# Input row statistics moved from the Vector engine to the Scalar engine for chunks 2 and up, with the job tables and the Pool/Vector tile split retimed

A Trainium2 kernel in raw Bass, reviewed for correctness before it was run.

## The reference

~~~python
import numpy as np
import jax
import jax.numpy as jnp
def _softmax(x, axis=-1):
    return jax.nn.softmax(x, axis=axis)
def _gelu(x):
    return jax.nn.gelu(x, approximate=True)
def _silu(x):
    return jax.nn.silu(x)
def _sigmoid(x):
    return jax.nn.sigmoid(x)
def _layernorm(x, axis=-1, eps=1e-05):
    m = jnp.mean(x, axis=axis, keepdims=True)
    v = jnp.var(x, axis=axis, keepdims=True)
    return (x - m) / jnp.sqrt(v + eps)
def _scatter_add(tgt, idx, src, axis=0):
    return tgt.at[idx].add(src)
def _segment_sum(src, seg, n):
    return jax.ops.segment_sum(src, seg, n)
kernel_name = 'mk_seq_preln_d1_jaxref_r4_bf00db'
def setup_inputs(seed: int=0):
    np.random.seed(seed)
    _w = jnp.asarray
    def _L0_attn_setup():
        import jax, jax.numpy as jnp
        import numpy as np
        D_MODEL = 256
        EXPAND = 2
        D_INNER = EXPAND * D_MODEL
        D_STATE = 16
        D_CONV = 4
        DT_RANK = D_INNER
        BATCH, SEQ = (2, 256)
        EPS = 1e-05
        def _rmsnorm(x, w):
            var = jnp.mean(jnp.square(x), axis=-1, keepdims=True)
            return x * jax.lax.rsqrt(var + EPS) * w
        def _forward(x, rms_w, W_in, conv_w, conv_b, W_x, W_dt, A_log, W_out):
            B, L, _ = x.shape
            residual = x
            xn = _rmsnorm(x, rms_w)
            xr = xn @ W_in
            xs, res = jnp.split(xr, 2, axis=-1)
            xc = jnp.transpose(xs, (0, 2, 1))
            xc = jnp.pad(xc, ((0, 0), (0, 0), (D_CONV - 1, 0)))
            xc = jax.lax.conv_general_dilated(xc, conv_w, window_strides=(1,), padding='VALID', dimension_numbers=('NCH', 'OIH', 'NCH'), feature_group_count=D_INNER)
            xc = xc + conv_b[None, :, None]
            xs = jax.nn.silu(jnp.transpose(xc, (0, 2, 1)))
            x_ssm = xs @ W_x
            dt, Bm, Cm = jnp.split(x_ssm, [D_INNER, D_INNER + D_STATE], axis=-1)
            dt = jax.nn.softplus(dt @ W_dt)
            A = -jnp.exp(A_log)
            A_disc = jnp.exp(A[None, None] * dt[..., None])
            Bx = dt[..., None] * Bm[:, :, None, :] * xs[..., None]
            def step(h, inp):
                Ad_t, Bx_t, C_t = inp
                h = Ad_t * h + Bx_t
                y = jnp.einsum('bdn,bn->bd', h, C_t)
                return (h, y)
            h0 = jnp.zeros((B, D_INNER, D_STATE), xs.dtype)
            _, ys = jax.lax.scan(step, h0, (jnp.transpose(A_disc, (1, 0, 2, 3)), jnp.transpose(Bx, (1, 0, 2, 3)), jnp.transpose(Cm, (1, 0, 2))))
            y = jnp.transpose(ys, (1, 0, 2))
            y = y * jax.nn.silu(res)
            out = y @ W_out
            return residual + out
        key = jax.random.key(seed)
        ks = jax.random.split(key, 9)
        s = 0.02
        return {'x': jax.random.normal(ks[0], (BATCH, SEQ, D_MODEL), jnp.float32), 'rms_w': jnp.ones((D_MODEL,), jnp.float32), 'W_in': jax.random.normal(ks[1], (D_MODEL, 2 * D_INNER), jnp.float32) * s, 'conv_w': jax.random.normal(ks[2], (D_INNER, 1, D_CONV), jnp.float32) * 0.2, 'conv_b': jax.random.normal(ks[3], (D_INNER,), jnp.float32) * 0.02, 'W_x': jax.random.normal(ks[4], (D_INNER, DT_RANK + 2 * D_STATE), jnp.float32) * s, 'W_dt': jax.random.normal(ks[5], (DT_RANK, D_INNER), jnp.float32) * s, 'A_log': jax.random.normal(ks[6], (D_INNER, D_STATE), jnp.float32), 'W_out': jax.random.normal(ks[7], (D_INNER, D_MODEL), jnp.float32) * s}
    _L0_attn_in = _L0_attn_setup()
    def _L0_ffn_setup():
        import jax, jax.numpy as jnp
        import numpy as np
        D_MODEL = 256
        D_FF = 704
        N_EXPERTS = 8
        key = jax.random.key(seed)
        k_in, k1, k2, k3 = jax.random.split(key, 4)
        scale = 0.02
        inputs = jax.random.normal(k_in, (4, N_EXPERTS * 512, D_MODEL), dtype=jnp.float32)
        w1 = jax.random.normal(k1, (N_EXPERTS, D_MODEL, D_FF), dtype=jnp.float32) * scale
        w3 = jax.random.normal(k3, (N_EXPERTS, D_MODEL, D_FF), dtype=jnp.float32) * scale
        w2 = jax.random.normal(k2, (N_EXPERTS, D_FF, D_MODEL), dtype=jnp.float32) * scale
        return {'inputs': inputs, 'w1': w1, 'w3': w3, 'w2': w2}
    _L0_ffn_in = _L0_ffn_setup()
    _d = {'L0_attn_x': _L0_attn_in['x'], 'L0_attn_rms_w': _L0_attn_in['rms_w'], 'L0_attn_W_in': _L0_attn_in['W_in'], 'L0_attn_conv_w': _L0_attn_in['conv_w'], 'L0_attn_conv_b': _L0_attn_in['conv_b'], 'L0_attn_W_x': _L0_attn_in['W_x'], 'L0_attn_W_dt': _L0_attn_in['W_dt'], 'L0_attn_A_log': _L0_attn_in['A_log'], 'L0_attn_W_out': _L0_attn_in['W_out'], 'L0_ffn_w1': _L0_ffn_in['w1'], 'L0_ffn_w3': _L0_ffn_in['w3'], 'L0_ffn_w2': _L0_ffn_in['w2']}
    _x0 = _d['L0_attn_x']
    _d['L0_attn_x'] = jax.random.normal(jax.random.fold_in(jax.random.key(seed), 1), (1, 4096, 256), dtype=_x0.dtype)
    del _x0
    return _d
def reference(L0_attn_x, L0_attn_rms_w, L0_attn_W_in, L0_attn_conv_w, L0_attn_conv_b, L0_attn_W_x, L0_attn_W_dt, L0_attn_A_log, L0_attn_W_out, L0_ffn_w1, L0_ffn_w3, L0_ffn_w2):
    def _L0_attn_ref(x, rms_w, W_in, conv_w, conv_b, W_x, W_dt, A_log, W_out):
        import jax, jax.numpy as jnp
        import numpy as np
        D_MODEL = 256
        EXPAND = 2
        D_INNER = EXPAND * D_MODEL
        D_STATE = 16
        D_CONV = 4
        DT_RANK = D_INNER
        BATCH, SEQ = (2, 256)
        EPS = 1e-05
        def _rmsnorm(x, w):
            var = jnp.mean(jnp.square(x), axis=-1, keepdims=True)
            return x * jax.lax.rsqrt(var + EPS) * w
        def _forward(x, rms_w, W_in, conv_w, conv_b, W_x, W_dt, A_log, W_out):
            B, L, _ = x.shape
            residual = x
            xn = _rmsnorm(x, rms_w)
            xr = xn @ W_in
            xs, res = jnp.split(xr, 2, axis=-1)
            xc = jnp.transpose(xs, (0, 2, 1))
            xc = jnp.pad(xc, ((0, 0), (0, 0), (D_CONV - 1, 0)))
            xc = jax.lax.conv_general_dilated(xc, conv_w, window_strides=(1,), padding='VALID', dimension_numbers=('NCH', 'OIH', 'NCH'), feature_group_count=D_INNER)
            xc = xc + conv_b[None, :, None]
            xs = jax.nn.silu(jnp.transpose(xc, (0, 2, 1)))
            x_ssm = xs @ W_x
            dt, Bm, Cm = jnp.split(x_ssm, [D_INNER, D_INNER + D_STATE], axis=-1)
            dt = jax.nn.softplus(dt @ W_dt)
            A = -jnp.exp(A_log)
            A_disc = jnp.exp(A[None, None] * dt[..., None])
            Bx = dt[..., None] * Bm[:, :, None, :] * xs[..., None]
            def step(h, inp):
                Ad_t, Bx_t, C_t = inp
                h = Ad_t * h + Bx_t
                y = jnp.einsum('bdn,bn->bd', h, C_t)
                return (h, y)
            h0 = jnp.zeros((B, D_INNER, D_STATE), xs.dtype)
            _, ys = jax.lax.scan(step, h0, (jnp.transpose(A_disc, (1, 0, 2, 3)), jnp.transpose(Bx, (1, 0, 2, 3)), jnp.transpose(Cm, (1, 0, 2))))
            y = jnp.transpose(ys, (1, 0, 2))
            y = y * jax.nn.silu(res)
            out = y @ W_out
            return residual + out
        return _forward(x, rms_w, W_in, conv_w, conv_b, W_x, W_dt, A_log, W_out)
    def _L0_ffn_ref(inputs, w1, w3, w2):
        import jax, jax.numpy as jnp
        import numpy as np
        D_MODEL = 256
        D_FF = 704
        N_EXPERTS = 8
        B, T, D = inputs.shape
        E = w1.shape[0]
        C = T // E
        x = inputs.reshape(B, E, C, D)
        gate = jnp.einsum('becd,edf->becf', x, w1)
        up = jnp.einsum('becd,edf->becf', x, w3)
        h = jax.nn.silu(gate) * up
        out = jnp.einsum('becf,efd->becd', h, w2)
        return out.reshape(B, T, D)
    x = L0_attn_x
    x = x + _L0_attn_ref(_layernorm(x, axis=-1), L0_attn_rms_w, L0_attn_W_in, L0_attn_conv_w, L0_attn_conv_b, L0_attn_W_x, L0_attn_W_dt, L0_attn_A_log, L0_attn_W_out)
    x = x + _L0_ffn_ref(_layernorm(x, axis=-1), L0_ffn_w1, L0_ffn_w3, L0_ffn_w2)
    return x
_drawn_inputs = setup_inputs
def setup_inputs(seed=0):
    import zlib
    import numpy as np
    out = dict(_drawn_inputs(seed))
    spreads = {'L0_attn_rms_w': (1.0, 0.2)}
    factors = {}
    for name, (base, spread) in spreads.items():
        noise = np.random.default_rng([zlib.crc32(name.encode()), seed]).standard_normal(out[name].shape)
        drawn = base * np.exp(spread * noise) if base else spread * noise
        out[name] = jnp.asarray(drawn.astype(out[name].dtype))
    for name, factor in factors.items():
        out[name] = (out[name] * factor).astype(out[name].dtype)
    return out
~~~

## The kernel before

This version passed the check below.

Parts that the change does not touch are left out, as marked.

~~~python
import concourse.bass as bass
from concourse import mybir
from contextlib import ExitStack
f32 = mybir.dt.float32
bf16 = mybir.dt.bfloat16
ALU = mybir.AluOpType
ACT = mybir.ActivationFunctionType
def mamba_moe_layer(nc, x, rms_w, W_in, conv_w, conv_b, W_x, W_dt, A_log, W_out, w1, w3, w2, out):
    T, D = x.shape[1], x.shape[2]
    DI, N = A_log.shape
    TAPS = conv_w.shape[2]
    E, _, FF = w1.shape
    P = 128
    TC = T // E
    NT = TC // P
    KD = D // P
    ND = DI // P
    HALO = TAPS - 1
    NG = 2
    GPD = N // NG
    Q = ND * GPD
    NS = Q * NG
    RING = 4
    HC = 4
    LAG = 3
    AHEAD = 3
    SG = 4
    SQ = SG // NG
    POOL_BU = (1, 4, 7, 10, 11, 14, 17, 18, 21, 22, 23, 24, 27, 29)
    DVE_BU = tuple(q for q in range(Q) if q not in POOL_BU)
    POOL_BU_0 = (1, 2, 6, 8, 12, 13, 18, 19, 22, 23, 28, 30)
    DVE_BU_0 = tuple(q for q in range(Q) if q not in POOL_BU_0)
    FT = FF // P
    FR = FF - FT * P
    W = 2 * N
    assert FR * 2 == P and Q % RING == 0 and Q % HC == 0 and TC == 512 and GPD * NG == N and N % SG == 0
    EPS = 1e-5
    ctx = ExitStack()
    with ctx:
        def sb(name, shape, dt=f32):
            return ctx.enter_context(nc.sbuf_tensor(name, shape, dt))
        def pb(name):
            return ctx.enter_context(nc.psum_tensor(name, [P, TC], f32))
        def sem(name):
            return ctx.enter_context(nc.semaphore(name))
        b_all = sb("b_all", [P, N, TC])
        c_all = sb("c_all", [P, N, TC])
        ring = sb("ring", [P, RING, NG, TC])
        hc = sb("hc", [P, HC, NG, TC])
        dt_ = sb("dt_", [P, ND, TC])
# ... lines 51 to 53 left out
        sres = [sb(f"sres{b}", [P, ND, TC]) for b in range(2)]
        xin = sb("xin", [P, NT, D])
        xT = sb("xT", [P, KD, TC])
        xpre = sb("xpre", [P, ND, HALO + TC])
        hb = sb("hb", [P, FT + 1, TC])
        x1 = sb("x1", [P, NT, D])
        xn2 = xin
        bc_s = hb[0:W, FT, :]
        w_a = sb("w_a", [P, KD * 2 * DI])
# ... lines 63 to 74 left out
        bn = sb("bn", [P, NT, 6])
        mv = sb("mv", [P, NT, 2])
        bn2 = sb("bn2", [P, NT, 6])
        mv2 = sb("mv2", [P, NT, 2])
        st = sb("st", [P, 3, 8, NT])
        st2 = sb("st2", [P, 4, NT])
        consts = sb("consts", [P, 2, NT])
# ... lines 82 to 84 left out
        wc_kept = nc.dram_tensor("wc_kept", [P, ND * DI], f32, kind="Internal")
        bc_kept = nc.dram_tensor("bc_kept", [W, TC], f32, kind="Internal")
# ... lines 87 to 94 left out
        NB = len(gbank)
        PLAN = [
# ... lines 97 to 107 left out
        SETUP = [
# ... lines 109 to 112 left out
        FIRST = [
# ... lines 114 to 123 left out
        LAST = [
# ... lines 125 to 129 left out
        BANKS = {"XT": KD, "OXT": KD}
        WHOLE = ("IN", "CV", "RES", "DT", "GATE", "UP", "TAIL", "YT", "XT", "OXT", "M", "DOWN")
# ... lines 132 to 145 left out
        for i in range(-1, E + 1):
            added = {k: until for _, _, name, k, until in plan(i) if name == "CV"}
            for at, part, name, k, until in plan(i):
                on, of = here(part, i)
                if name == "CV":
                    continue
                for j in range(BANKS.get(name, 1) if on else 0):
                    b = min(range(NB), key=lambda b: out_at[b])
                    made[b] += 1
                    assert name not in ("M", "DOWN") or used[b] in WHOLE
                    used[b] = name
                    PLACE[of, name, k * BANKS.get(name, 1) + j] = b, made[b]
                    out_at[b] = i * Q + until
                    if name == "IN" and i >= 0:
                        made[b] += 1
                        PLACE[of, "CV", k] = b, made[b]
                        out_at[b] = i * Q + added[k]
        full = [sem(f"full{b}") for b in range(NB)]
# ... lines 164 to 188 left out
        def read_out(ins, i, name, k):
            ins.then_inc(free[PLACE[i, name, k][0]], 1)
        class Event:
            def __init__(self, name, number, in_first=None):
                self.sem, self.number = sem("s_" + name), number
                self.in_first = number if in_first is None else in_first
            def wait(self, e, c, j=None):
                if j is None:
                    j = self.in_first if c == 0 else self.number
                n = c * self.number + j + (self.in_first - self.number if c > 0 else 0)
                if n > 0:
                    e.wait_ge(self.sem, n)
            def by(self, ins):
                ins.then_inc(self.sem, 1)
        x_in, x1_in, w13_in, w2_in, stored, win_in, wc_in, bc_out = (Event(n, k) for n, k in (
            ("x_in", 16), ("x1_in", 16), ("w13_in", 64), ("w2_in", 32), ("stored", 16), ("win_in", 16), ("wc_in", 16), ("bc_out", 16)))
        b_in = [Event(f"b_in{g}", 16) for g in range(N // SG)]
        c_in = [Event(f"c_in{g}", 16) for g in range(N // SG)]
        bn_ok = Event("bn_ok", 1)
        stats = Event("stats", 1)
        roots = Event("roots", 5)
        scales = Event("scales", 1)
        xn_ok = Event("xn_ok", NT)
        halo_ok = Event("halo_ok", 1)
        xs_ok = Event("xs_ok", ND)
        soft = Event("soft", 3 * ND)
        u_ok = Event("u_ok", ND)
        ub_ok = Event("ub_ok", ND)
        sr_ok = Event("sr_ok", 1)
        bud_ok = Event("bud_ok", len(DVE_BU), len(DVE_BU_0))
        bup_ok = Event("bup_ok", len(POOL_BU), len(POOL_BU_0))
        e_ok = Event("e_ok", NS)
        h_ok = Event("h_ok", NS)
        st_ok = Event("st_ok", Q // 2)
        ch_ok = Event("ch_ok", Q)
        y_ok = Event("y_ok", Q)
        yv_ok = Event("yv_ok", ND)
        x1a_ok = Event("x1a_ok", NT)
        bn2_ok = Event("bn2_ok", 1)
        stats2 = Event("stats2", 1)
        m_ok = Event("m_ok", NT // 2)
        pre_ok = Event("pre_ok", NT // 2)
        roots2 = Event("roots2", 3)
        scales2 = Event("scales2", 1)
        xn2_ok = Event("xn2_ok", NT)
        silu_ok = Event("silu_ok", 3)
        def before(tiles, q):
            return sum(t < q for t in tiles)
        def pool_bu(c):
            return POOL_BU if c > 0 else POOL_BU_0
        def dve_bu(c):
            return DVE_BU if c > 0 else DVE_BU_0
        def wait_bu(e, c, q):
            if q in pool_bu(c):
                bup_ok.wait(e, c, before(pool_bu(c), q) + 1)
            else:
                bud_ok.wait(e, c, before(dve_bu(c), q) + 1)
        def wait_all_bu(e, c, q):
            bup_ok.wait(e, c, before(pool_bu(c), q))
            bud_ok.wait(e, c, before(dve_bu(c), q))
        def tile_before(c, q, by):
            return (c, q - by) if q >= by else (c - 1, q - by + Q)
        s_small, s_wx_in, s_wdt_in, s_wout_in = sem("s_small"), sem("s_wx_in"), sem("s_wdt_in"), sem("s_wout_in")
        s_id, s_rwl, s_tap = sem("s_id"), sem("s_rwl"), sem("s_tap")
# ... lines 253 to 264 left out
        def summed(c):
            return xin if c == E - 1 else x1
        def normed(c):
            return x1 if c == E - 1 else xn2
        POOL_CONSTS = 10
        spare = (ubank, ybank, *ebank)
        FED = 2
        block = ctx.enter_context(nc.Block())
        def rows(t, c):
            return t[0, bass.ds(c * TC, TC), :].rearrange("(b p) d -> p b d", p=P)
        def run(table, table0, last, group, always=False):
            for i in range(E + 1):
                on = {"next": (has_next(i), i + 2, i), "front": (has_front(i), i + 1, i),
# ... lines 278 to 286 left out
        def _(e):
            def load_x(c):
                e.dma_start(xin[:, :, :], rows(x, c)).then_inc(x_in.sem, 16)
            def load_x1(c):
                e.dma_start(summed(c)[:, :, :], rows(x, c)).then_inc(x1_in.sem, 16)
# ... lines 292 to 307 left out
            def load_b(c, g):
                wait_all_bu(e, c - 1, Q - GPD + SQ * (g + 1))
                bc_out.wait(e, c)
                e.dma_start(b_all[:, SG * g:SG * (g + 1), :], bc_kept[SG * g:SG * (g + 1), :].unsqueeze(0).broadcast_to([P, SG, TC])
                            ).then_inc(b_in[g].sem, 16)
            def load_c(c, g):
                ch_ok.wait(e, c - 1, Q - GPD + SQ * (g + 1))
                e.dma_start(c_all[:, SG * g:SG * (g + 1), :], bc_kept[N + SG * g:N + SG * (g + 1), :].unsqueeze(0).broadcast_to([P, SG, TC])
                            ).then_inc(c_in[g].sem, 16)
# ... lines 317 to 333 left out
            def iteration(i):
# ... lines 335 to 343 left out
                if has_next(i) and i > 0:
                    wait_full(e, i - 1, "XT", KD - 1)
                    wait_full(e, i, "OXT", KD - 1)
                    load_x(i + 2)
                if has_front(i):
# ... lines 349 to 353 left out
                if has_back(i) and i < E:
                    if i == E - 1:
                        wait_full(e, i, "OXT", KD - 1)
                        load_x1(i)
                    wait_full(e, i, "UP", FT - 1)
# ... lines 359 to 387 left out
        def _(e):
# ... lines 389 to 394 left out
            step(e.affine_select(out=ident[:, :], in_=ident[:, :], compare_op=ALU.not_equal, fill=1.0,
                                 base=0, pattern=[[-1, P]], channel_multiplier=1))
            for n, value in enumerate((EPS, EPS * EPS)):
                step(e.memset(consts[:, n, :], value))
            step(e.memset(state[:, :, :], 0.0))
            step(e.memset(st[:, :, :, :], 0.0))
            step(e.memset(taken[:, :], 0.0))
            step(e.memset(hb[W:FR, FT, :], 0.0))
# ... lines 403 to 405 left out
            def front(c, i):
                roots.wait(e, c, 4)
                xn_ok.wait(e, c - 1)
                x1a_ok.wait(e, c - 3)
                mine = st[:, c % 3, :, :]
                scales.by(e.tensor_tensor(mine[:, 3:7:3, :], mine[:, 4:8:3, :], mine[:, 2, :].unsqueeze(1).broadcast_to([P, 2, NT]), ALU.mult))
            def u_of(d):
                def job(c, i):
                    wait_dt(e, c, d)
# ... lines 415 to 418 left out
            def bu(c, q):
                d, n = q // GPD, q % GPD * NG
                u_ok.wait(e, c, d + 1)
                if d == 0 or (c, d) == (0, 1):
                    b_in[n // SG].wait(e, c)
                if c == 0 and before(POOL_BU_0, q) == before(POOL_BU_0, FED):
                    bup_ok.wait(e, 0, before(POOL_BU_0, FED))
                cb, qb = tile_before(c, q, RING)
                ch_ok.wait(e, cb, qb + 1)
                st_ok.wait(e, cb, qb // 2 + 1)
                bup_ok.by(e.tensor_tensor(ring[:, q % RING, :, :], b_all[:, n:n + NG, :],
                                          u[:, d, :].unsqueeze(1).broadcast_to([P, NG, TC]), ALU.mult))
            def group(c, q):
                n = q % GPD * NG
                if (c, q) == (E - 1, Q - 1):
                    h_ok.wait(e, c, NG * q + 1)
                    y_ok.wait(e, c, q + 1 - HC)
                    ch_ok.by(e.tensor_tensor(hc[:, q % HC, 0, :], ring[:, q % RING, 0, :], c_all[:, n, :], ALU.mult))
                    return
                h_ok.wait(e, c, NG * (q + 1))
                if q < GPD:
                    c_in[n // SG].wait(e, c)
                y_ok.wait(e, c, q + 1 - HC)
                ch_ok.by(e.tensor_tensor(hc[:, q % HC, :, :], ring[:, q % RING, :, :], c_all[:, n:n + NG, :], ALU.mult))
                r = q + AHEAD
                if r < Q and r in pool_bu(c):
                    bu(c, r)
                elif r >= Q and has_scan(c + 1) and r - Q in pool_bu(c + 1):
                    bu(c + 1, r - Q)
            def back(c, i):
                roots2.wait(e, c)
                xn2_ok.wait(e, c - 1)
                scales2.by(e.tensor_tensor(st2[:, 3, :], st2[:, 2, :], st2[:, 1, :], ALU.mult))
            front(0, -2)
            front(1, -1)
            for q in range(FED, AHEAD):
                if q in POOL_BU_0:
                    bu(0, q)
            table = [(4, "scan", u_of(ND - 1)), (10, "back", back), (21, "next", front), (24, "front", u_of(0)),
                     (27, "front", u_of(1)), (29, "front", u_of(2))]
            table0 = [(3, "late", u_of(1)), (7, "late", u_of(2)), (10, "late", u_of(3)), (23, "next", front),
                      (27, "front", u_of(0)), (28, "front", u_of(1)), (29, "front", u_of(2))]
            run(table, table0, [], group)
        @block.vector
        def _(e):
            def taps():
                for d in range(ND):
                    for k in range(TAPS - 1):
                        e.tensor_scalar(cdiag[:, d, k, :], ident[:, :], cw[:, d, k:k + 1], None, ALU.mult).then_inc(s_cd, 1)
            def normal_first():
                scales.wait(e, 0)
                for b in range(NT // 2, NT):
                    xn_ok.by(e.tensor_scalar(xin[:, b, :], xin[:, b, :], st[:, 0, 4, b:b + 1], st[:, 0, 3, b:b + 1], ALU.mult, ALU.add))
            def turned_first():
                e.wait_ge(s_rwl, 16)
                bank = wait_full(e, -2, "XT", 1)
                read_out(e.tensor_scalar(xT[:, 1, :], bank[:, :], rw[:, 1:2], None, ALU.mult), -2, "XT", 1)
            def weights_x():
                e.wait_ge(s_wx_in, 16)
                e.tensor_copy(wbc[:, :, :], wx_ld[:, :, DI:DI + W]).then_inc(s_wb, 1)
                for j in range(ND - 1):
                    if j == 2:
# ... lines 481 to 505 left out
            def fed(c, i):
# ... lines 507 to 509 left out
                bud_ok.wait(e, 0, 1)
                bup_ok.by(take())
            def take():
                return e.tensor_copy(taken[:, :], ident[0:1, 0:1])
            def row_stats(c, src, tmp, dst, first, second):
# ... lines 515 to 521 left out
                second.by(last)
            def x_stats(c, i):
                x_in.wait(e, c)
                stats.wait(e, c - 1)
                roots.wait(e, c - 1)
                row_stats(c, xin, bn, mv, bn_ok, stats)
            def dt_of(d):
                def job(c, i):
                    soft.wait(e, c, 3 * (d + 1))
                    e_ok.wait(e, c - 1, GPD * NG * (d + 1))
                    u_ok.wait(e, c - 1, d + 1)
                    bank = wait_full(e, i, "DT", d)
# ... lines 534 to 545 left out
            def group(c, q):
# ... lines 547 to 561 left out
                elif q + 1 == Q and has_scan(c + 1):
                    bu(c + 1, 0)
            def gated(d):
                def job(c, i):
                    bank = wait_full(e, i, "YT", d)
# ... lines 567 to 588 left out
            def gated_last(c, i):
                sr_ok.wait(e, c)
                for t in range(2):
                    bank, two = wait_full(e, i, "YT", ND - 1 + t), slice(2 * t * P, 2 * (t + 1) * P)
                    mine = sres[c % 2][:, ND - 1, two]
                    read_out(e.tensor_tensor(mine, bank[:, two], mine, ALU.mult), i, "YT", ND - 1 + t)
            def normal_last(c, i):
                roots2.wait(e, c)
# ... lines 597 to 606 left out
            def turned_last(c, i):
                bank = wait_full(e, i, "OXT", 1)
                read_out(e.tensor_copy(xT[:, 1, :], bank[:, :]), i, "OXT", 1)
            def hidden_last(c, i):
                silu_ok.wait(e, c, 1)
# ... lines 612 to 617 left out
            def add_last(c, i):
                wait_read(e, i, "M", 1)
                for b in range(NT):
                    bank, row = wait_full(e, i, "DN", b), summed(c)[:, b, :]
                    read_out(e.tensor_tensor(row, row, bank[:, 0:D], ALU.add), i, "DN", b)
            def hidden(f):
                def job(c, i):
                    silu_ok.wait(e, c, 2)
                    bank = wait_full(e, i, "UP", f)
                    read_out(e.tensor_tensor(hb[:, f, :], hb[:, f, :], bank[:, :], ALU.mult), i, "UP", f)
                return job
            def hidden_tail(c, i):
                silu_ok.wait(e, c, 3)
                bank = wait_full(e, i, "TAIL", 0)
                read_out(e.tensor_tensor(hb[FR:P, FT, :], hb[FR:P, FT, :], bank[FR:P, :], ALU.mult), i, "TAIL", 0)
            e.wait_ge(s_id, POOL_CONSTS)
            x_stats(0, -2)
            normal_first()
            weights_x()
            e.wait_ge(s_cw_in, 16)
            for d in range(ND):
                convolve_first(d)
            x_stats(1, -1)
            taps()
            dt_of(0)(0, -1)
            first_u()
            table = [(4, "back", gated(ND - 1)), (8, "back", m_stats), (12, "scan", gated(0)), (17, "front", dt_of(0)),
                     (19, "next", x_stats), (19, "scan", gated(1)), (20, "back", hidden(0)), (20, "back", hidden(1)),
                     (20, "back", hidden_tail), (21, "back", hidden(2)), (22, "back", hidden(3)), (23, "back", hidden(4)),
                     (26, "front", dt_of(1)), (27, "front", dt_of(2)), (28, "ahead y", gated(2)), (30, "scan y", gated(2)),
                     (30, "front", dt_of(ND - 1))]
            table0 = [(0, "late", fed), (4, "late", dt_of(1)), (5, "late", dt_of(2)), (9, "late", dt_of(3)),
                      (19, "next", x_stats), (19, "scan", gated(0)), (23, "scan", gated(1)), (27, "front", dt_of(0)),
                      (27, "front", dt_of(1)), (29, "front", dt_of(2)), (30, "scan", gated(2)), (30, "front", dt_of(ND - 1))]
            last = [(1, "back", last_c), (1, "back", gated_last), (2, "back", m_stats), (6, "back", normal_last),
                    (6, "back", turned_last), (6, "back", summed_last), (7, "back", hidden_last), (7, "back", add_last)]
            run(table, table0, last, group)
        @block.scalar
        def _(e):
            LOG_EXP = "natural_log_exp_and_others"
            e.dma_start(rw[:, :], rms_w.rearrange("(d p) -> p d", p=P), allow_slow_non_contiguous=True).then_inc(s_rwl, 16)
            e.dma_start(cw[:, :, :], conv_w.rearrange("(d p) a k -> p d (a k)", p=P)).then_inc(s_cw_in, 16)
            e.dma_start(cb[:, :], conv_b.rearrange("(d p) -> p d", p=P), allow_slow_non_contiguous=True).then_inc(s_small, 16)
            e.dma_start(a_neg[:, :, :], A_log.rearrange("(d p) n -> p d n", p=P)).then_inc(s_small, 16)
            e.preload_act_table_set(LOG_EXP)
            e.wait_ge(s_id, POOL_CONSTS)
            def group(c, q):
                d = q // GPD
                wait_dt(e, c, d)
                for n in range(NG):
                    j = q * NG + n
                    h_ok.wait(e, c, j - 1)
                    k = q % GPD * NG + n
                    e_ok.by(e.activation(ebank[j % 2][:, :], dt_[:, d, :], ACT.Exp, scale=a_neg[:, d, k:k + 1]))
                if q % 2 == 0 and (q > 0 or c > 0):
                    cs, qs = tile_before(c, q, 2)
                    h_ok.wait(e, cs, NG * (qs + 2))
                    st_ok.by(e.activation(state[:, qs:qs + 2, :], ring[:, qs % RING:qs % RING + 2, :, TC - 1], ACT.Copy))
                if q + 1 < Q and (q + 1) % GPD == 0:
                    u_bank(c, d + 1)
                elif q + 1 == Q and has_scan(c + 1):
                    u_bank(c + 1, 0)
            def u_bank(c, d):
                u_ok.wait(e, c, d + 1)
                bud_ok.wait(e, c, before(dve_bu(c), d * GPD))
                ub_ok.by(e.activation(ubank[:, :], u[:, d, :], ACT.Copy))
            def move(name, k, i, dst, scale=1.0):
                bank = wait_full(e, i, name, k)
                read_out(e.activation(dst, bank[:, :], ACT.Copy, scale=scale), i, name, k)
            def rooted(c, i):
                stats.wait(e, c)
                scales.wait(e, c - 1)
                x1a_ok.wait(e, c - 3)
                mine, eps, eps2 = st[:, c % 3, :, :], consts[:, 0, 0:1], consts[:, 1, 0:1]
                roots.by(e.activation(mine[:, 0, :], mv[:, :, 1], ACT.Ln, scale=1.0 + EPS, bias=eps2))
                roots.by(e.activation(mine[:, 1, :], mv[:, :, 1], ACT.Ln, bias=eps))
                roots.by(e.activation(mine[:, 2, :], mv[:, :, 0], ACT.Copy, scale=-1.0))
                roots.wait(e, c, 2)
                roots.by(e.activation(mine[:, 4:8:3, :], mine[:, 0:2, :], ACT.Exp, scale=-0.5))
                roots.wait(e, c, 4)
                roots.by(e.activation(mine[:, 5, :], mine[:, 7, :], ACT.Identity, bias=1.0))
            def normal(c, i):
                scales.wait(e, c)
                for b in range(NT):
                    xn_ok.by(e.activation(xin[:, b, :], xin[:, b, :], ACT.Identity,
                                          bias=st[:, c % 3, 3, b:b + 1], scale=st[:, c % 3, 4, b:b + 1]))
            def turned(name):
                def job(c, i):
                    for k in range(KD):
                        move(name, k, i, xT[:, k, :], rw[:, k:k + 1] if name == "XT" else 1.0)
                return job
            def before_conv(*ds):
                def job(c, i):
                    for d in ds:
                        if c > 0:
                            wait_dt(e, c - 1, d)
                        bank = wait_full(e, i, "IN", d)
                        e.activation(xpre[:, d, HALO:HALO + TC], bank[:, :], ACT.Copy)
                        read_out(e.activation(bank[:, :], bank[:, :], ACT.Copy, scale=cw[:, d, HALO:TAPS]), i, "IN", d)
                return job
            def convolved(d):
# ... lines 719 to 721 left out
                return job
            def res(*ds):
                def job(c, i):
                    if has_back(i):
# ... lines 726 to 729 left out
            def halo(c, i):
                wait_read(e, i, "CV", ND - 1)
                halo_ok.by(e.activation(xpre[:, :, 0:HALO], xpre[:, :, TC:TC + HALO], ACT.Copy))
            def xs_silus(c, i):
                halo_ok.wait(e, c - 1)
                for d in range(ND):
                    xs_ok.by(e.activation(xs[:, d, :], xs[:, d, :], ACT.Silu, bias=cb[:, d:d + 1]))
            def res_silu(c, i):
                wait_read(e, i, "RES", ND - 1)
                sr_ok.by(e.activation(sres[c % 2][:, :, :], sres[c % 2][:, :, :], ACT.Silu))
            def silus(c, i):
# ... lines 741 to 745 left out
                e.preload_act_table_set(LOG_EXP)
            def silus_first(c, i):
                halo(c, i)
                e.preload_act_table(ACT.Silu)
                xs_silus(c, i)
                res_silu(c - 1, i - 1)
                e.preload_act_table_set(LOG_EXP)
            def bc_read(c, i):
                bc_out.wait(e, c - 1)
                bank = wait_full(e, i, "BC", 0)
                read_out(e.activation(bc_s, bank[0:W, :], ACT.Copy), i, "BC", 0)
            def y_read(d):
                def job(c, i):
                    y_ok.wait(e, c, GPD * (d + 1))
                    if d > 0:
                        wait_full(e, c, "YT", d - 1)
# ... lines 762 to 764 left out
                return job
            def softplus(d):
                def job(c, i):
                    raw, part = wait_full(e, i, "DT", d), xpre[:, d, HALO:HALO + TC]
# ... lines 769 to 791 left out
            def residual_rows(c, i, t):
                for b in (2 * t, 2 * t + 1):
                    bank = wait_free(e, i, "M", b // 2) if b % 2 == 0 else gbank[PLACE[i, "M", b // 2][0]]
                    dst = bank[:, b % 2 * D:(b % 2 + 1) * D]
                    x1a_ok.by(e.activation(dst, summed(c)[:, b, :], ACT.Identity,
# ... lines 797 to 811 left out
            def scales_last(c, i):
# ... lines 813 to 816 left out
                for b in range(2, NT):
                    e.activation(normed(c)[:, b, :], bank[:, (b - 2) * D:(b - 1) * D], ACT.Identity,
                                 bias=st2[:, 3, b:b + 1], scale=st2[:, 1, b:b + 1]).then_inc(s_nl, 1)
            def turned_last(c, i):
                move("OXT", 0, i, xT[:, 0, :])
# ... lines 822 to 848 left out
            def down_out(t):
                def job(c, i):
                    pre_ok.wait(e, c, t + 1)
                    bank = wait_full(e, i, "DOWN", t)
                    read_out(e.activation(x1[:, 2 * t:2 * t + 2, :], bank[:, :].rearrange("p (b d) -> p b d", b=2), ACT.Copy), i, "DOWN", t)
                return job
            def gate(*fs):
                def job(c, i):
                    for f in fs:
                        move("GATE", f, i, hb[:, f, :])
                return job
            def tails(c, i):
                bank = wait_full(e, i, "TAIL", 0)
                silu_ok.by(e.activation(hb[FR:P, FT, :], bank[0:FR, :], ACT.Copy))
            def gate_silus(c, i):
                e.preload_act_table(ACT.Silu)
                if has_front(i):
# ... lines 866 to 870 left out
                e.preload_act_table_set(LOG_EXP)
            rooted(0, -2)
            scales.wait(e, 0)
            for b in range(NT // 2):
                xn_ok.by(e.activation(xin[:, b, :], xin[:, b, :], ACT.Identity, bias=st[:, 0, 3, b:b + 1], scale=st[:, 0, 4, b:b + 1]))
            e.wait_ge(s_rwl, 16)
            move("XT", 0, -2, xT[:, 0, :], rw[:, 0:1])
            def tap(d):
                bank = wait_full(e, -1, "IN", d)
                e.activation(xs[:, d, :], bank[:, :], ACT.Copy, scale=cw[:, d, HALO:TAPS]).then_inc(s_tap, 1)
            def silu_first(d):
                wait_read(e, -1, "IN", d)
                xs_ok.by(e.activation(xs[:, d, :], xs[:, d, :], ACT.Silu, bias=cb[:, d:d + 1]))
            e.wait_ge(s_cw_in, 16)
            tap(0)
            e.wait_ge(s_small, 32)
            e.activation(a_neg[:, :, :], a_neg[:, :, :], ACT.Exp).then_inc(s_an, 1)
            e.wait_ge(s_an, 1)
            e.activation(a_neg[:, :, :], a_neg[:, :, :], ACT.Copy, scale=-1.0).then_inc(s_an, 1)
            e.wait_ge(s_an, 2)
            e.preload_act_table(ACT.Silu)
            tap(1)
            e.wait_ge(s_tr, ND)
            e.activation(wxT[:, ND - 1, :], spare[ND - 1][:, :], ACT.Copy).then_inc(s_wx, 1)
            tap(2)
            silu_first(0)
            tap(3)
            silu_first(1)
            silu_first(2)
            e.wait_ge(s_wb, 1)
            e.wait_ge(s_pr, 1)
            e.activation(wc_first[:, :, 0:P], ubank[:, :].rearrange("p (k n) -> p k n", k=ND), ACT.Copy).then_inc(s_wc, 1)
            silu_first(3)
            e.preload_act_table_set(LOG_EXP)
            rooted(1, -1)
            softplus(0)(0, -1)
            bc_read(0, -1)
            table = [(0, "front", before_conv(0, 1)), (2, "front", before_conv(2, 3)), (2, "back", y_read(ND - 1)),
                     (3, "front", convolved(0)), (4, "front", convolved(1)), (5, "front", convolved(2)), (5, "back", residual(0, 1)),
                     (7, "front", convolved(3)), (8, "front", silus), (9, "back", rooted2), (9, "back", m_copy),
                     (10, "scan", y_read(0)), (11, "front", res(0, 1)), (12, "back", normal2), (13, "front", res(2, 3)),
                     (13, "front", bc_read), (14, "back", turned("OXT")), (16, "front", softplus(0)), (17, "back", gate(0, 1)),
                     (18, "back", gate(2, 3)), (18, "scan", y_read(1)), (19, "back", gate(4)), (19, "back", tails),
                     (20, "back", gate_silus), (22, "next", rooted), (24, "front", softplus(1)), (25, "front", softplus(2)),
                     (26, "ahead y", y_read(2)), (27, "scan y", y_read(2)), (29, "next", normal), (30, "front", softplus(ND - 1)),
                     (31, "next", turned("XT"))]
            table += [(24, "back", down_on(0)), (26, "back", down_on(1)), (28, "ahead", residual(0)), (30, "ahead", residual(1)), (29, "back", down_out(0)),
                      (31, "back", down_out(1))]
            last = [(2, "back", y_last), (3, "back", scales_last), (3, "back", turned_last), (5, "back", silus_last)]
            table0 = [(1, "late", wc_first_part), (2, "scan", first_u), (2, "late", wc_rest(1)), (4, "late", softplus(1)),
                      (4, "late", wc_rest(2)), (5, "late x", normal), (5, "late", softplus(2)), (7, "late", softplus(3)),
                      (10, "late", res(0, 1)), (11, "late", res(2, 3)), (11, "late x", turned("XT")), (13, "scan", y_read(0)),
                      (14, "front", before_conv(0, 1)), (16, "front", convolved(0)), (16, "front", before_conv(2, 3)),
                      (18, "front", convolved(1)), (18, "front", convolved(2)), (19, "front", convolved(3)),
                      (19, "front", silus_first), (20, "scan", y_read(1)), (20, "front", res(0, 1)), (22, "front", res(2, 3)),
                      (24, "front", bc_read), (25, "next", rooted), (25, "front", softplus(0)), (27, "front", softplus(1)),
                      (27, "scan", y_read(2)), (28, "next", normal), (29, "front", softplus(2)), (30, "front", softplus(ND - 1)),
                      (31, "next", turned("XT"))]
            run(table, table0, last, group)
        @block.tensor
        def _(e):
            def product(out_ap, terms):
                for n, (a, b) in enumerate(terms):
                    last = e.matmul(out_ap, a, b, start=(n == 0), stop=(n == len(terms) - 1))
                return last
            def cols(n):
                return slice(n * P, (n + 1) * P)
            def turn_block(bank, b, src):
                return e.matmul(bank[:, cols(b)], src, ident[:, :], is_transpose=True, start=(b == 0), stop=(b == NT - 1),
                                skip_group_check=True)
            def add_on(out_ap, terms):
                for n, (a, b) in enumerate(terms):
                    last = e.matmul(out_ap, a, b, start=False, stop=(n == len(terms) - 1), skip_group_check=True)
                return last
            def weights_x(*js):
                e.wait_ge(s_id, POOL_CONSTS)
                e.wait_ge(s_wx_in, 16)
# ... lines 948 to 957 left out
            def weights_rest(h):
                def job(c, i):
                    bank = wait_free(e, -1, "WC", h)
                    ks, n = (range(ND), slice(P, 2 * P)) if h == 0 else (range(2 * h - 2, 2 * h), slice(2 * P, DI))
                    for j, k in enumerate(ks):
                        wide = n.stop - n.start
# ... lines 964 to 971 left out
            def group(i, q):
                c, q = tile_before(i, q, LAG)
                if not has_scan(c):
                    return
                d, k = q // GPD, q % GPD
                if k == 0:
                    yv_ok.wait(e, c, d)
# ... lines 979 to 1002 left out
            def project_ahead(t):
                def job(c, i):
                    e.wait_ge(s_wout_in, 16)
                    for k in range(ND - 1):
                        wait_read(e, c, "YT", k)
                    x1a_ok.wait(e, c, 2 * t + 2)
                    bank = gbank[PLACE[i, "M", t][0]]
                    for b in range(2):
# ... lines 1011 to 1026 left out
            def turn_last(c, i):
                banks = [wait_free(e, i, "OXT", k) for k in range(KD)]
                for b in (0, 2, 1, 3):
                    if b < 2:
# ... lines 1031 to 1104 left out
            def project(t):
                def job(c, i):
                    e.wait_ge(s_wout_in, 16)
                    wait_read(e, i, "YT", ND - 1)
                    x1a_ok.wait(e, c, 2 * t + 2)
                    bank = gbank[PLACE[i, "M", t][0]]
                    for b in range(2):
# ... lines 1112 to 1114 left out
            def expand(name, f):
                def job(c, i):
                    if (name, f) == ("GATE", 0):
                        w13_in.wait(e, c)
                        for k in range(KD):
                            wait_read(e, i, "OXT", k)
                    bank = wait_free(e, i, name, f)
                    filled(product(bank[:, :], [(w13[:, k, int(name == "UP"), cols(f)], xT[:, k, :]) for k in range(KD)]), i, name, f)
# ... lines 1123 to 1181 left out
_INS = ["L0_attn_x", "L0_attn_rms_w", "L0_attn_W_in", "L0_attn_conv_w", "L0_attn_conv_b", "L0_attn_W_x", "L0_attn_W_dt",
        "L0_attn_A_log", "L0_attn_W_out", "L0_ffn_w1", "L0_ffn_w3", "L0_ffn_w2"]
def kernel(**inputs):
# ... lines 1185 to 1190 left out
    for name in _INS:
        a = _np.ascontiguousarray(inputs[name])
        arrays[f"in_{name}_dram"] = a
        args.append(nc.dram_tensor(f"in_{name}_dram", a.shape, _mybir.dt.from_np(a.dtype), kind="ExternalInput").ap())
    shape = inputs["L0_attn_x"].shape
    args.append(nc.dram_tensor("out_dram", shape, f32, kind="ExternalOutput").ap())
# ... lines 1197 to 1200 left out
~~~

## The change

The Vector engine carries the scan and is the busiest engine, so the mean and variance of each later input chunk move to the Scalar engine. Row sums come from a `Copy` with `accum_out`, and centred squares come from a `Square` with bias minus the mean. The factor 1/D is folded into the `Ln` scales. The mandatory elementwise outputs go into the first two blocks of `u`, which the current chunk no longer needs. Tile 21 of the input products moves from Pool to Vector, and Pool's `front` moves later to follow the new root times.

~~~diff
--- before.py
+++ after.py
@@ -25,9 +25,9 @@
     LAG = 3
     AHEAD = 3
     SG = 4
     SQ = SG // NG
-    POOL_BU = (1, 4, 7, 10, 11, 14, 17, 18, 21, 22, 23, 24, 27, 29)
+    POOL_BU = (1, 4, 7, 10, 11, 14, 17, 18, 22, 23, 24, 27, 29)
     DVE_BU = tuple(q for q in range(Q) if q not in POOL_BU)
     POOL_BU_0 = (1, 2, 6, 8, 12, 13, 18, 19, 22, 23, 28, 30)
     DVE_BU_0 = tuple(q for q in range(Q) if q not in POOL_BU_0)
     FT = FF // P
@@ -206,8 +206,9 @@
         c_in = [Event(f"c_in{g}", 16) for g in range(N // SG)]
         bn_ok = Event("bn_ok", 1)
         stats = Event("stats", 1)
         roots = Event("roots", 5)
+        sums = Event("sums", NT)
         scales = Event("scales", 1)
         xn_ok = Event("xn_ok", NT)
         halo_ok = Event("halo_ok", 1)
         xs_ok = Event("xs_ok", ND)
@@ -453,11 +454,11 @@
             front(1, -1)
             for q in range(FED, AHEAD):
                 if q in POOL_BU_0:
                     bu(0, q)
-            table = [(4, "scan", u_of(ND - 1)), (10, "back", back), (21, "next", front), (24, "front", u_of(0)),
+            table = [(4, "scan", u_of(ND - 1)), (10, "back", back), (23, "next", front), (24, "front", u_of(0)),
                      (27, "front", u_of(1)), (29, "front", u_of(2))]
-            table0 = [(3, "late", u_of(1)), (7, "late", u_of(2)), (10, "late", u_of(3)), (23, "next", front),
+            table0 = [(3, "late", u_of(1)), (7, "late", u_of(2)), (10, "late", u_of(3)), (26, "next", front),
                       (27, "front", u_of(0)), (28, "front", u_of(1)), (29, "front", u_of(2))]
             run(table, table0, [], group)
         @block.vector
         def _(e):
@@ -641,14 +642,14 @@
             taps()
             dt_of(0)(0, -1)
             first_u()
             table = [(4, "back", gated(ND - 1)), (8, "back", m_stats), (12, "scan", gated(0)), (17, "front", dt_of(0)),
-                     (19, "next", x_stats), (19, "scan", gated(1)), (20, "back", hidden(0)), (20, "back", hidden(1)),
+                     (19, "scan", gated(1)), (20, "back", hidden(0)), (20, "back", hidden(1)),
                      (20, "back", hidden_tail), (21, "back", hidden(2)), (22, "back", hidden(3)), (23, "back", hidden(4)),
                      (26, "front", dt_of(1)), (27, "front", dt_of(2)), (28, "ahead y", gated(2)), (30, "scan y", gated(2)),
                      (30, "front", dt_of(ND - 1))]
             table0 = [(0, "late", fed), (4, "late", dt_of(1)), (5, "late", dt_of(2)), (9, "late", dt_of(3)),
-                      (19, "next", x_stats), (19, "scan", gated(0)), (23, "scan", gated(1)), (27, "front", dt_of(0)),
+                      (19, "scan", gated(0)), (23, "scan", gated(1)), (27, "front", dt_of(0)),
                       (27, "front", dt_of(1)), (29, "front", dt_of(2)), (30, "scan", gated(2)), (30, "front", dt_of(ND - 1))]
             last = [(1, "back", last_c), (1, "back", gated_last), (2, "back", m_stats), (6, "back", normal_last),
                     (6, "back", turned_last), (6, "back", summed_last), (7, "back", hidden_last), (7, "back", add_last)]
             run(table, table0, last, group)
@@ -683,17 +684,38 @@
                 ub_ok.by(e.activation(ubank[:, :], u[:, d, :], ACT.Copy))
             def move(name, k, i, dst, scale=1.0):
                 bank = wait_full(e, i, name, k)
                 read_out(e.activation(dst, bank[:, :], ACT.Copy, scale=scale), i, name, k)
+            def x_sums(*bs):
+                def job(c, i):
+                    x_in.wait(e, c)
+                    bup_ok.wait(e, i, before(pool_bu(i), 2 * GPD))
+                    for b in bs:
+                        sums.by(e.activation(u[:, b // 2, b % 2 * D:(b % 2 + 1) * D], xin[:, b, :], ACT.Copy, accum_out=mv[:, b, 0:1]))
+                return job
+            def x_mean(c, i):
+                sums.wait(e, c - 2)
+                x1a_ok.wait(e, c - 3)
+                roots.by(e.activation(st[:, c % 3, 2, :], mv[:, :, 0], ACT.Copy, scale=-1.0 / D))
+            def x_squares(*bs):
+                def job(c, i):
+                    roots.wait(e, c, 1)
+                    for b in bs:
+                        last = e.activation(u[:, b // 2, b % 2 * D:(b % 2 + 1) * D], xin[:, b, :], ACT.Square, bias=st[:, c % 3, 2, b:b + 1], accum_out=mv[:, b, 1:2])
+                    if NT - 1 in bs:
+                        stats.by(last)
+                return job
             def rooted(c, i):
                 stats.wait(e, c)
                 scales.wait(e, c - 1)
                 x1a_ok.wait(e, c - 3)
                 mine, eps, eps2 = st[:, c % 3, :, :], consts[:, 0, 0:1], consts[:, 1, 0:1]
-                roots.by(e.activation(mine[:, 0, :], mv[:, :, 1], ACT.Ln, scale=1.0 + EPS, bias=eps2))
-                roots.by(e.activation(mine[:, 1, :], mv[:, :, 1], ACT.Ln, bias=eps))
-                roots.by(e.activation(mine[:, 2, :], mv[:, :, 0], ACT.Copy, scale=-1.0))
-                roots.wait(e, c, 2)
+                of = 1.0 if c < 2 else 1.0 / D
+                roots.by(e.activation(mine[:, 0, :], mv[:, :, 1], ACT.Ln, scale=(1.0 + EPS) * of, bias=eps2))
+                roots.by(e.activation(mine[:, 1, :], mv[:, :, 1], ACT.Ln, scale=of, bias=eps))
+                if c < 2:
+                    roots.by(e.activation(mine[:, 2, :], mv[:, :, 0], ACT.Copy, scale=-1.0))
+                roots.wait(e, c, 3)
                 roots.by(e.activation(mine[:, 4:8:3, :], mine[:, 0:2, :], ACT.Exp, scale=-0.5))
                 roots.wait(e, c, 4)
                 roots.by(e.activation(mine[:, 5, :], mine[:, 7, :], ACT.Identity, bias=1.0))
             def normal(c, i):
@@ -908,11 +930,12 @@
             table = [(0, "front", before_conv(0, 1)), (2, "front", before_conv(2, 3)), (2, "back", y_read(ND - 1)),
                      (3, "front", convolved(0)), (4, "front", convolved(1)), (5, "front", convolved(2)), (5, "back", residual(0, 1)),
                      (7, "front", convolved(3)), (8, "front", silus), (9, "back", rooted2), (9, "back", m_copy),
                      (10, "scan", y_read(0)), (11, "front", res(0, 1)), (12, "back", normal2), (13, "front", res(2, 3)),
-                     (13, "front", bc_read), (14, "back", turned("OXT")), (16, "front", softplus(0)), (17, "back", gate(0, 1)),
-                     (18, "back", gate(2, 3)), (18, "scan", y_read(1)), (19, "back", gate(4)), (19, "back", tails),
-                     (20, "back", gate_silus), (22, "next", rooted), (24, "front", softplus(1)), (25, "front", softplus(2)),
+                     (13, "front", bc_read), (14, "back", turned("OXT")), (16, "front", softplus(0)), (17, "back", gate(0, 1)), (17, "next", x_sums(0, 1)),
+                     (18, "back", gate(2, 3)), (18, "scan", y_read(1)), (19, "back", gate(4)), (19, "back", tails), (19, "next", x_sums(2, 3)),
+                     (20, "back", gate_silus), (21, "next", x_mean), (21, "next", x_squares(0, 1)), (22, "next", x_squares(2, 3)),
+                     (23, "next", rooted), (24, "front", softplus(1)), (25, "front", softplus(2)),
                      (26, "ahead y", y_read(2)), (27, "scan y", y_read(2)), (29, "next", normal), (30, "front", softplus(ND - 1)),
                      (31, "next", turned("XT"))]
             table += [(24, "back", down_on(0)), (26, "back", down_on(1)), (28, "ahead", residual(0)), (30, "ahead", residual(1)), (29, "back", down_out(0)),
                       (31, "back", down_out(1))]
@@ -921,10 +944,11 @@
                       (4, "late", wc_rest(2)), (5, "late x", normal), (5, "late", softplus(2)), (7, "late", softplus(3)),
                       (10, "late", res(0, 1)), (11, "late", res(2, 3)), (11, "late x", turned("XT")), (13, "scan", y_read(0)),
                       (14, "front", before_conv(0, 1)), (16, "front", convolved(0)), (16, "front", before_conv(2, 3)),
                       (18, "front", convolved(1)), (18, "front", convolved(2)), (19, "front", convolved(3)),
-                      (19, "front", silus_first), (20, "scan", y_read(1)), (20, "front", res(0, 1)), (22, "front", res(2, 3)),
-                      (24, "front", bc_read), (25, "next", rooted), (25, "front", softplus(0)), (27, "front", softplus(1)),
+                      (19, "front", silus_first), (20, "scan", y_read(1)), (20, "front", res(0, 1)), (22, "front", res(2, 3)), (23, "next", x_sums(0, 1)),
+                      (24, "front", bc_read), (24, "next", x_sums(2, 3)), (25, "next", x_mean), (25, "next", x_squares(0, 1)), (26, "next", x_squares(2, 3)),
+                      (26, "next", rooted), (25, "front", softplus(0)), (27, "front", softplus(1)),
                       (27, "scan", y_read(2)), (28, "next", normal), (29, "front", softplus(2)), (30, "front", softplus(ND - 1)),
                       (31, "next", turned("XT"))]
             run(table, table0, last, group)
         @block.tensor
~~~

## The check

The check is the build for the chip, then a run in the instruction-level simulator with its race detector on. The run must end, and the outputs must be finite and agree with the reference within bounds. The ways it can end:

A. it passes
B. a data race: two accesses to the same memory (SBUF, PSUM or DRAM) that nothing orders, a PSUM bank conflict among them
C. a semaphore race: a wait that different increments can meet, or an increment or clear that is not ordered with a wait and can change what the wait sees
D. deadlock or hang: instructions wait on each other for ever, whether the build finds the cycle, the simulator stops, or the run times out
E. NaN or inf turns up in an output or on the way
F. wrong values: finite, but they differ from the reference by more than the check allows
G. a read of memory that was never written or still holds another tile's data, or an access out of bounds
H. the build refuses the kernel: no space, an operand or instruction that the hardware rules do not allow, or a check of the builder such as low-precision accumulation
I. the chip stops the program with an error

## The review, before the run

Sizes: P=128, TC=512, D=256, NT=4, ND=4, GPD=8, Q=32, E=8. A "next" job runs with c = i+2.

**Scratch in `u` (highest risk).** `x_sums` and `x_squares` write `u[:, b // 2, b % 2 * D:(b % 2 + 1) * D]`, which is all of `u[:,0]` and `u[:,1]`.
- Pool's `bu` reads these blocks for tiles 0–15. `bup_ok.wait(e, i, before(pool_bu(i), 2 * GPD))` covers them. Six tiles lie below 16 in both tuples. For i≥1 the count is 13i−1+6, which matches 12 increments in chunk 0 and 13 in each later chunk.
- `u_bank(i,0)` and `u_bank(i,1)` read them on Scalar itself, the latter after group 7. That is long before job 17 (23 in chunk 0), and later `h_ok` waits order it as well.
- Vector's `bu` appears to read `ubank`, because `u_bank` waits `bud_ok` before overwriting that bank. Its body is not shown.
- The next writer is Pool's `u_of(0)` of chunk i+1, at 24 (27 in `table0`). Its dt wait alone would not order it after the squares, since `softplus(0)` can precede them. Pool's `front` now runs at 23 (26) and waits `roots.wait(e, c, 4)`. That increment is the `Exp`, issued after `stats.wait(e, c)`, hence after every square. When `has_next` is false there is no scratch write.

**`sums`.** There are four increments per chunk, starting at c=2. `sums.wait(e, c - 2)` gives 4, 8, and so on. Correct.

**`roots`.** There are still five per chunk. For c<2 they are Ln, Ln, Copy, Exp, Identity. For c≥2 they are `x_mean`, Ln, Ln, Exp, Identity. The wait raised to 3 covers both Ln results in either order. For c=2, `x_squares` waits 11 and Pool waits 14, which is the Exp.

**`stats`.** Two Vector increments come first, then one Scalar increment per chunk. Scalar has already waited for 2 in `rooted(1, -1)` before it makes the third, so no wait can be met by the wrong increment. Only the last square signals. That is the in-order pattern `row_stats` already uses with `second.by(last)`.

**`mv` and `st`.**
- `mv` column 0 is rewritten only after `x_mean` was waited on through `roots`. Column 1 is rewritten only after both Ln reads were waited on.
- `st[:, c % 3, 2, :]` was last read by `front(c-3)`. `normal(c-1)` already waited on `scales`, and `x1a_ok.wait(e, c - 3)` is kept.

**`xin`.** `x_in.wait(e, c)` is now on Scalar. `load_x(c+1)` still follows the XT transpose of c, which follows `normal(c)` on Scalar, so no load overtakes a statistics read.

**Deadlock.**
- Scalar at 17 waits on `x_in`. `load_x` needs OXT of iteration i, which Scalar already consumed at 14.
- Pool at 23 waits for Scalar at 23. Pool has issued the `bu` tiles through 26 and finished products through 22 or 23. Vector can therefore give Scalar the scans that group 23 needs. Chunk 0 at 26 works the same way.
- Scalar's `normal` at 29 (28) follows `front`.
- SP's lines before `load_x` are not shown. The earlier Vector wait at 19 had nearly the same dependence.

**Tile 21.** `DVE_BU`, `Event` sizes, `wait_bu` and `wait_all_bu` all derive from the tuple. A Vector run of 19, 20, 21 has the same shape as 9, 10, 11 in chunk 0. Ring slot 1 needs products and state of tile 17, both available then.

**Numerics.** `st[...,2]` is −sum/D. The squares sum to D·var. `scale=(1.0 + EPS) * of` and `scale=of` restore the previous arguments of Ln. All visible declarations default to fp32.

**Tables and build.** `gate_silus` (20) and `silus_first` (19) restore `LOG_EXP` before the squares. The Trainium skill's page "ScalarE: Activation LUTs" says cheap functions appear in every set. It does not name `Square` among them, so membership is inferred. `accum_out` targets are `[P,1]`, and no SBUF is added.

Least trusted place: the reuse of `u[:,0:2]`, which rests on `front` preceding `u_of(0)` in Pool's table and on no hidden reader of `u`. After it comes the `accum_out` completion signal.

A 82%, B 7%, C 2%, D 3%, E 1%, F 2%, G 1%, H 2%, I 0%.

Forecast: A

## The result

The version passed the check. It also gave the right result on a Trainium2 chip.

## An earlier try

An earlier version of this change failed with a data race:

~~~text
RaceCondition: Single-core race (core 0)
WRITE(u) without proper synchronization with prior op WRITE(u) which is Activation instruction #143, but this WRITE is only synchronized with Activation instructions through #136.
Prior Instruction I-5034 : ACT Activation wait:S[s_bup_ok]>=3 out=[dt.float32@u_set:[[2048, 128], [1, 256]], dt.float32@mv_set:[[8, 128], [1, 1]]] in=[dt.float32@xin_set:[[1024, 128], [1, 256]], 0, 1, 0] func=ActivationFunctionType.Copy  update:S[s_sums]++1
Current Instruction I-5035 : ACT Activation out=[dt.float32@u_set:[[2048, 128], [1, 256]], dt.float32@mv_set+2:[[8, 128], [1, 1]]] in=[dt.float32@xin_set+256:[[1024, 128], [1, 256]], 0, 1, 0] func=ActivationFunctionType.Copy  update:S[s_sums]++1
~~~

From that version to this one:

~~~diff
--- before.py
+++ after.py
@@ -682,31 +682,31 @@
                 u_ok.wait(e, c, d + 1)
                 bud_ok.wait(e, c, before(dve_bu(c), d * GPD))
                 ub_ok.by(e.activation(ubank[:, :], u[:, d, :], ACT.Copy))
             def move(name, k, i, dst, scale=1.0):
                 bank = wait_full(e, i, name, k)
                 read_out(e.activation(dst, bank[:, :], ACT.Copy, scale=scale), i, name, k)
             def x_sums(*bs):
                 def job(c, i):
                     x_in.wait(e, c)
-                    bup_ok.wait(e, i, before(pool_bu(i), GPD))
+                    bup_ok.wait(e, i, before(pool_bu(i), 2 * GPD))
                     for b in bs:
-                        sums.by(e.activation(u[:, 0, 0:D], xin[:, b, :], ACT.Copy, accum_out=mv[:, b, 0:1]))
+                        sums.by(e.activation(u[:, b // 2, b % 2 * D:(b % 2 + 1) * D], xin[:, b, :], ACT.Copy, accum_out=mv[:, b, 0:1]))
                 return job
             def x_mean(c, i):
                 sums.wait(e, c - 2)
                 x1a_ok.wait(e, c - 3)
                 roots.by(e.activation(st[:, c % 3, 2, :], mv[:, :, 0], ACT.Copy, scale=-1.0 / D))
             def x_squares(*bs):
                 def job(c, i):
                     roots.wait(e, c, 1)
                     for b in bs:
-                        last = e.activation(u[:, 0, 0:D], xin[:, b, :], ACT.Square, bias=st[:, c % 3, 2, b:b + 1], accum_out=mv[:, b, 1:2])
+                        last = e.activation(u[:, b // 2, b % 2 * D:(b % 2 + 1) * D], xin[:, b, :], ACT.Square, bias=st[:, c % 3, 2, b:b + 1], accum_out=mv[:, b, 1:2])
                     if NT - 1 in bs:
                         stats.by(last)
                 return job
             def rooted(c, i):
                 stats.wait(e, c)
                 scales.wait(e, c - 1)
                 x1a_ok.wait(e, c - 3)
                 mine, eps, eps2 = st[:, c % 3, :, :], consts[:, 0, 0:1], consts[:, 1, 0:1]
                 of = 1.0 if c < 2 else 1.0 / D
~~~

## Which parts matter

Each of these was run through the same check:

- the change without its part at lines 29 to 29 (from `POOL_BU = (1, 4, 7, 10, 11, 14, 17, 18, 21, 22, 23, 24, 27, 29)`) of the kernel before: passed the check
- the change without its part at lines 692 to 695 (from `roots.by(e.activation(mine[:, 0, :], mv[:, :, 1], ACT.Ln, scale=1.0 + `) of the kernel before: failed with a data race ("RaceCondition: Single-core race (core 0) / READ(st) without proper synchronization with prior op WRITE(st) which is Activation instruction #165, but this READ is only synchronized with Activation instructions through #164. / Prior Instruction I-5079 : ACT Activation out=[dt.float32@st_set+68:[[96, 128], [1, 4]]] in=[dt.float32@mv_set+1:[[8, 128], [2, 4]], dt.float32@consts_set:[[8, 128], [1, 1]], 1, 0] func=ActivationFunctionType.Ln  update:S[s_roots]++1")

## Why

Four orderings matter here. Runs bear directly on the first and the third; the second and the fourth rest on reading the code.

**Scratch writes on one engine.** `Copy` and `Square` with `accum_out` must also write a full elementwise output, and that output lands in `u`. The earlier try sent every block to `u[:, 0, 0:D]`. The tool reported a WRITE(u) against a prior WRITE(u), both by the Scalar engine. The prior instruction reads `xin_set` at offset 0 and writes `mv_set`, so it is b=0. The current one reads `xin_set+256` and writes `mv_set+2`, so it is b=1. No wait stood between them, and sharing an instruction stream did not count as order.

The passing version writes `u[:, b // 2, b % 2 * D:(b % 2 + 1) * D]`. The four blocks become four disjoint areas of 256 columns: two in `u[:, 0]` and two in `u[:, 1]`. The squares use the same four areas again. They come after the sums because `x_mean` executes `sums.wait(e, c - 2)`, which means four increments at c=2. `x_squares` then executes `roots.wait(e, c, 1)`, which waits on `x_mean` itself.

**Readers of the second block.** Using `u[:, 1]` is why the wait grew from `GPD` to `2 * GPD`. In the failed try the wait was `s_bup_ok>=3`. That is chunk 0, where tiles 1, 2 and 6 lie below 8. With 16 as the limit, both tuples give six tiles. The new wait therefore also covers Pool products that read `u[:, 1]`. Keeping `GPD` with the four-area layout was not run.

**Counting `roots`.** From chunk 2 on, the five increments are `x_mean`, Ln, Ln, Exp, Identity. Waiting for 2 would cover `x_mean` and the first Ln only. `roots.wait(e, c, 3)` covers the second Ln as well. In chunks 0 and 1 the third increment is the `Copy`, so 3 is safe there too.

The run with lines 692 to 695 left as before shows the slip. The unsynchronised write is at `st_set+68`, with `consts_set` offset 0 as bias. Since 68 = 64 + 4, this is slot 1 of the buffer with c % 3 = 2, that is, the second Ln. The next reader of that slot is the Exp over `mine[:, 0:2, :]`. The old text also issues a sixth increment against an Event sized 5, but the race was reported first. What the extra increment would do alone was not run.

These waits matter beyond the detector. The Trainium skill's page "VectorE: DVE Perf Modes" reports a ScalarE accumulator output read stale when the next op uses it as `scale` with no semaphore between.

**The next writer of `u`.** Pool's `u_of(0)` overwrites `u[:, 0]`. In Pool's tables `front` stands at 23 before `u_of(0)` at 24, and at 26 before 27. `front` waits `roots.wait(e, c, 4)`, the Exp, which comes after `stats.wait(e, c)` and so after the last square. Putting `front` after `u_of(0)` would remove that order. This was not run, and another path through lines left out might still hold it.

**Numbers.** `x_mean` scales the sum by `-1.0 / D`, so the squares are centred. `of = 1.0 if c < 2 else 1.0 / D` turns their sum into the variance. Chunks 0 and 1 keep the Vector statistics and a factor of 1. A wrong factor was not tested alone: the run with the old lines 692 to 695 also lacked the 1/D, but it stopped on the race.

Moving tile 21 is not needed for correctness. The run without that part passed. The evidence does not settle whether leaving `front` at its old places would stall, nor what the hidden lines rely on.

## On a chip

A simulator pass alone leaves open whether `Square` is in the table set loaded by `LOG_EXP`: the Trainium skill's page "ScalarE: Activation LUTs" says a missing function does not fault but writes wrong, smooth-looking values, though the back end normally inserts a load. For this version the stated correct result on a Trainium2 chip shows that `Square` gave usable values in the run made; it does not tell whether the set holds the function or a load was inserted. Timing and the accuracy margin on the chip are not shown.

## The review in hindsight

The forecast was right. Two steps carried it. One was the count of `roots`: "The wait raised to 3 covers both Ln results in either order". The run with the old `rooted` lines raced on exactly the second Ln. The other was working out `before(pool_bu(i), 2 * GPD)` as six tiles for both tuples, which the code bears out though no run isolates it.

There is one real gap. The scratch section followed Pool and Vector accesses, and Scalar's own earlier reads in `u_bank`, but never Scalar's own repeated writes. Within each job two blocks write `u` one after the other with no wait between them, and the squares then rewrite what the sums wrote. The earlier try failed on this hazard. The index expression shows that the four areas are disjoint, and `sums.wait(e, c - 2)` followed by `roots.wait(e, c, 1)` shows that the squares follow the sums. The review quoted the index and counted both waits, but did not join them to this question.

Its least trusted place, the reuse of `u[:,0:2]`, was the right buffer. The reasons given were Pool's table order and hidden readers, not same-engine overlap.

## What to carry to other kernels

When an `accum_out` form is used only for its sum, treat its elementwise output as a real write. Give each instruction its own area or put a wait between them, because two writes on one engine to the same bytes were reported as a race. When an increment is inserted ahead of others on one semaphore, recount every wait that names a position, since the old number may then cover one producer fewer. If the scratch grows into another block, extend the wait on that block's readers with it.
